# Gated cross-attention, then a gated top-two mixture-of-experts feed-forward layer

A Trainium2 kernel in Tile, and a series of changes to it. Each change is traced through the code, then its result is given.

The kernel compacts each memory to its unmasked rows, at most 64 per batch, or takes `long_way` when a memory has more. A loop over `s` pipelines 16 tiles of 128 tokens through attention scores, probabilities, values, routing and normalisation, and stores the centred rows, each with its scale, in `xc_d`. Each token is ranked in its two experts' lists by matmuls, and further matmuls enter it in the PSUM bank `table`, from which `read_table` derives the row lists `ids` and `gids`; the first `EARLY` tiles are read ahead of the rest. Each `step` then gathers, transposes, multiplies and scatters expert tiles, using slots of `xall` as a ring and adding the results into `out`. All engines run in the order of the code under `tc.manual_schedule`, and Tile derives the waits from what each instruction reads and writes, except among scatters that `free` puts in one group.

## The kernel

This version passes the check below.

~~~python
import math
from contextlib import ExitStack
import concourse.bass as bass
import concourse.tile as tile
from concourse import mybir
from concourse.masks import make_identity
from concourse._compat import with_exitstack
FP = mybir.dt.float32
I32 = mybir.dt.int32
U32 = mybir.dt.uint32
AF = mybir.ActivationFunctionType
ALU = mybir.AluOpType
AX = mybir.AxisListType
PSUM = bass.MemoryType.PSUM
DRAM = bass.MemoryType.DRAM
PE, DVE, ACT, POOL, SP = (getattr(mybir.EngineType, n) for n in ("PE", "DVE", "Activation", "Pool", "SP"))
P = 128
B, S, D, M = 8, 256, 512, 256
E, I = 8, 192
T = B * S
TT = S // P
NT = T // P
HC = D // P
MC = M // P
IH = I // 2
LT = T // P
LS = 4
NS = LS * E
ND = 2 * (LT - LS)
NQ = NS + ND
EARLY = 10
CV = 64
NP = B // 2
N0 = 4
E1 = E + 1
LG, NM, DW, RS, R2 = D, D + E, D + E1, D + E1 + 1, D + E1 + 2
XU = D + E1 + 3
XW = D + 64
EPS = 1e-5
SC = 1.0 / math.sqrt(D)
BIG = 1e30
@with_exitstack
def gated_xattn_moe(ctx: ExitStack, tc: tile.TileContext, x, xT, ctxn, ctxT, mask, maskT, g_x, g_f, wr, wgu, wd, out):
    nc = tc.nc
    const = ctx.enter_context(tc.tile_pool(name="const", bufs=1))
    wp = ctx.enter_context(tc.tile_pool(name="w", bufs=1))
    xp = ctx.enter_context(tc.tile_pool(name="x", bufs=1))
    cp = ctx.enter_context(tc.tile_pool(name="ctx", bufs=3))
    wk = ctx.enter_context(tc.tile_pool(name="work", bufs=1))
    sm_ = ctx.enter_context(tc.tile_pool(name="small", bufs=4))
    rt = ctx.enter_context(tc.tile_pool(name="route", bufs=1))
    ps = ctx.enter_context(tc.tile_pool(name="ps", bufs=8, space=PSUM))
    dr = ctx.enter_context(tc.tile_pool(name="dr", bufs=1, space=DRAM))
    apart = []
    def make(pool, size, tag, bufs, shape, name):
        if not apart:
            return pool.tile(shape, FP, tag=tag, bufs=bufs, name=name)
        key = "bank" if tag == "ps" else name.split("_")[0]
        if key not in apart[0]:
            apart[0][key] = pool.tile([P, size], FP, tag=tag, bufs=bufs, name=name)
        n = math.prod(shape[1:])
        v = apart[0][key][0:shape[0], 0:n]
        return v if len(shape) == 2 else v.rearrange("p (a b) -> p a b", a=shape[1])
    def row(shape, name):
        return make(wk, 512, "row", 12, shape, name)
    def half(shape, name):
        return make(wk, 256, "half", 8, shape, name)
    def chunks(shape, name):
        return make(wk, 512, "xT", 4, shape, name)
    def bank(shape, name):
        return make(ps, 512, "ps", 8, shape, name)
    ident = const.tile([P, P], FP, name="ident")
    make_identity(nc, ident)
    ones = const.tile([P, P], FP, name="ones")
    nc.gpsimd.memset(ones, 1.0)
    expo = const.tile([P, 1], FP, name="expo")
    nc.gpsimd.memset(expo, -0.5)
    warm = const.tile([P, 1], FP, name="warm")
    nc.scalar.activation(warm, expo, AF.Exp)
    slot = const.tile([P, CV], FP, name="slot")
    nc.gpsimd.iota(slot, pattern=[[1, CV]], base=0, channel_multiplier=0, allow_small_or_imprecise_dtypes=True)
    mval = const.tile([P, MC, P], FP, name="mval")
    nc.gpsimd.memset(mval, 0.0)
    nc.gpsimd.iota(mval[:, :, 0], pattern=[[P, MC]], base=0, channel_multiplier=1, allow_small_or_imprecise_dtypes=True)
    mk0 = const.tile([P, B, MC], FP, name="mk0")
    nc.gpsimd.memset(mk0, 0.0)
    goff = const.tile([P, NP], FP, name="goff")
    for h in range(2):
        nc.gpsimd.iota(goff[h * CV:(h + 1) * CV, :], pattern=[[2 * M, NP]], base=h * M, channel_multiplier=0,
                       allow_small_or_imprecise_dtypes=True)
    below = const.tile([P, P], FP, name="below")
    nc.gpsimd.affine_select(out=below, in_=ones, pattern=[[1, P]], compare_op=ALU.is_gt, fill=0.0,
                            base=0, channel_multiplier=-1)
    busy = const.tile([P, D], FP, name="busy")
    nc.gpsimd.memset(busy, 0.0)
    mk8 = const.tile([P, B, MC], maskT.dtype, name="mk8")
    nc.sync.dma_start(out=mk8, in_=maskT)
    xall = xp.tile([P, NT, D], FP, name="xall")
    xs = [xall[:, i, :] for i in range(NT)]
    xTs = []
    def load_x(lo, hi):
        nc.sync.dma_start(out=xall[:, lo:hi, :], in_=x[lo * P:hi * P, :].rearrange("(i p) d -> p i d", p=P))
    def load_batch(b):
        t = cp.tile([P, HC, S], FP, tag="xT", bufs=3, name=f"xT_{b}")
        nc.sync.dma_start(out=t, in_=xT[b])
        xTs.append(t)
    wr_sb = wp.tile([P, HC, E], FP, name="wr_sb")
    nc.sync.dma_start(out=wr_sb, in_=wr)
    gates = const.tile([P, 2], FP, name="gates")
    nc.sync.dma_start(out=gates[:, 0:1], in_=g_x.unsqueeze(0).broadcast_to([P, 1]))
    nc.sync.dma_start(out=gates[:, 1:2], in_=g_f.unsqueeze(0).broadcast_to([P, 1]))
    load_x(0, TT)
    load_batch(0)
    load_batch(1)
    tg = const.tile([P, 2], FP, name="tg")
    wrc = wp.tile([P, HC, P], FP, name="wrc")
    GU, DN = HC * 2 * I, 2 * D
    wgu_sb = wp.tile([P, E * GU], FP, name="wgu_sb")
    wd_sb = wp.tile([IH, E * DN], FP, name="wd_sb")
    def load_half(n):
        e, part = divmod(n, 2)
        if part == 0:
            nc.sync.dma_start(out=wgu_sb[:, e * GU:(e + 1) * GU], in_=wgu[:, e * GU:(e + 1) * GU])
        else:
            nc.sync.dma_start(out=wd_sb[:, e * DN:(e + 1) * DN], in_=wd[:, e * DN:(e + 1) * DN])
    xc_d = dr.tile([T + 1, XW], FP, name="xc_d")
    mx = rt.tile([P, NT, 8], FP, name="mx")
    ix = rt.tile([P, NT, 8], U32, name="ix")
    table = bank([P, P], "table")
    ecol = const.tile([P, 4, E], FP, name="ecol")
    lbase = const.tile([1, E], FP, name="lbase")
    ltile = const.tile([P, E], FP, name="ltile")
    lfull = const.tile([1, E], FP, name="lfull")
    bump = const.tile([1, E], FP, name="bump")
    pick = const.tile([P, NS], FP, name="pick")
    cols = const.tile([P, P], FP, name="cols")
    idt = const.tile([P, NT, 2], FP, name="idt")
    prow = const.tile([P, 1], FP, name="prow")
    spare = const.tile([P, NQ], FP, name="spare")
    rowe = const.tile([P, E], FP, name="rowe")
    qplace = const.tile([P, ND], FP, name="qplace")
    zero = const.tile([1, XW], FP, name="zero")
    xadd = const.tile([P, NT, E1], FP, name="xadd")
    prs = [[const.tile([P, 2, CV], FP, name=f"pr_{h}_{t}") for t in range(TT)] for h in range(2)]
    xrs = [wk.tile([P, TT, XW], FP, name=f"xr_{k}") for k in range(4)]
    marks = [rt.tile([P, P], FP, name=f"mark_{k}") for k in range(2)]
    sofar = [rt.tile([P, P], FP, name=f"sofar_{k}") for k in range(2)]
    cTs = [cp.tile([P, HC, P + E1], FP, name=f"cT_{k}", bufs=1) for k in range(2)]
    KEEP = {}
    spacer = const.tile([1, 1], FP, name="spacer")
    def stats(src, nm):
        st = sm_.tile([P, 6], FP, tag="st", name=f"st_{nm}")
        nc.vector.bn_stats(st, src)
        mv = sm_.tile([P, 2], FP, tag="mv", name=f"mv_{nm}")
        nc.vector.bn_aggr(mv, st)
        return mv
    def turned(src, nm):
        pt = bank([P, HC, P], f"pt_{nm}")
        for c in range(HC):
            nc.tensor.transpose(pt[:, c, :], src[:, c * P:(c + 1) * P], ident)
        dst = chunks([P, HC, P], f"xT_{nm}")
        nc.scalar.copy(dst, pt)
        return dst
    cnt = rt.tile([P, B], FP, name="cnt")
    vgt = rt.tile([P, B], FP, name="vgt")
    hide = rt.tile([P, B, CV], FP, name="hide")
    vcol = rt.tile([P, NP], FP, name="vcol")
    nvcol = rt.tile([P, NP], FP, name="nvcol")
    many = rt.tile([1, 1], I32, name="many")
    few = rt.tile([P, 1], FP, name="few")
    gid = rt.tile([P, NP], U32, name="gid")
    mpos = rt.tile([P, B, MC], FP, name="mpos")
    cns = [cp.tile([P, D], FP, name=f"cn_{p}", tag="cn", bufs=NP) for p in range(NP)]
    cws = {}
    pidx = bank([P, P + NP], "pidx")
    def m_find():
        mkf = rt.tile([P, B, MC], FP, name="mkf")
        nc.vector.tensor_copy(mkf, mk8)
        nc.vector.tensor_copy(mk0[:, :, 1], mkf[:, :, 0])
        nc.vector.tensor_scalar(mpos, mkf, -1000.0, 1000.0, ALU.mult, ALU.add)
        pm, pn = bank([P, B, MC], "pm"), bank([P, B, MC], "pn")
        nc.tensor.matmul(pm, lhsT=below, rhs=mkf, start=True, stop=False)
        nc.tensor.matmul(pm, lhsT=ones, rhs=mk0, start=False, stop=True)
        nc.tensor.matmul(pn, lhsT=ones, rhs=mkf, start=True, stop=True)
        nc.vector.tensor_tensor(mpos, mpos, pm, ALU.add)
        KEEP["pn"] = pn
    def m_hot(p):
        oh = sm_.tile([P, MC, 2, CV], FP, tag="oh", bufs=2, name=f"oh_{p}")
        nc.vector.tensor_tensor(oh, slot.unsqueeze(1).unsqueeze(1).broadcast_to([P, MC, 2, CV]),
                                mpos.rearrange("p (n h) c -> p n c h", h=2)[:, p].unsqueeze(3).broadcast_to([P, MC, 2, CV]),
                                ALU.is_equal)
        KEEP["oh", p] = oh
    def m_pick(p):
        n, oh = P if p else 1, KEEP.pop(("oh", p))
        for c in range(MC):
            nc.tensor.matmul(pidx[:, p:p + n], lhsT=oh[:, c].rearrange("p h v -> p (h v)"), rhs=mval[:, c, 0:n],
                             start=(c == 0), stop=(c == MC - 1))
    def m_fetch(p):
        nc.vector.tensor_tensor(gid[:, p:p + 1], pidx[:, p:p + 1], goff[:, p:p + 1], ALU.add)
        nc.gpsimd.indirect_dma_start(out=cns[p], out_offset=None, in_=ctxn.rearrange("b m d -> (b m) d"),
                                     in_offset=bass.IndirectOffsetOnAxis(ap=gid[:, p:p + 1], axis=0))
    def m_count():
        nc.vector.tensor_reduce(cnt, KEEP.pop("pn"), AX.X, ALU.add)
        most = rt.tile([P, 1], FP, name="most")
        nc.vector.tensor_reduce(most, cnt, AX.X, ALU.max)
        nc.vector.tensor_copy(many, most[0:1, :])
        KEEP["most"] = most
    def m_gates():
        nc.vector.tensor_scalar(few, KEEP["most"], float(CV), None, ALU.is_le)
        nc.vector.tensor_scalar(vgt, cnt, 1.0, few, ALU.min, ALU.mult)
        nc.vector.tensor_scalar(vgt, vgt, tg[:, 0:1], None, ALU.mult)
        pairs = vgt.rearrange("p (n h) -> p h n", h=2)
        for h in range(2):
            nc.vector.tensor_copy(vcol[h * CV:(h + 1) * CV, :], pairs[h * CV:(h + 1) * CV, h, :])
        nc.vector.tensor_scalar(nvcol, vcol, -1.0, None, ALU.mult)
    def r_centre():
        pw = bank([P, HC, E], "pw")
        nc.tensor.matmul(pw, lhsT=ones, rhs=wr_sb, start=True, stop=True)
        wm = rt.tile([P, E], FP, name="wm")
        nc.vector.tensor_reduce(wm, pw.rearrange("p c e -> p e c"), AX.X, ALU.add)
        nc.vector.scalar_tensor_tensor(wrc[:, :, 0:E], wm.unsqueeze(1).broadcast_to([P, HC, E]), -1.0 / D, wr_sb,
                                       ALU.mult, ALU.add)
        for t in cTs:
            nc.gpsimd.tensor_copy(t[:, :, P:P + E1], wrc[:, :, 0:E1])
    def m_mean(p):
        if p:
            KEEP["cmv", p] = stats(cns[p], f"c{p}")
        else:
            whole, total = row([P, D], "whole"), sm_.tile([P, 1], FP, name="total")
            nc.scalar.activation(whole, cns[p], AF.Copy, scale=1.0 / D, accum_out=total)
            KEEP["cmv", p] = total
    def m_centre(p):
        g = row([P, D], f"cc_{p}")
        nc.scalar.activation(g, cns[p], AF.Identity, bias=KEEP["cmv", p][:, 0:1], scale=-1.0)
        KEEP["cc", p] = g
    def m_turn(p):
        g = KEEP.pop(("cc", p))
        pt = bank([P, HC, P], f"pt_c{p}")
        for c in range(HC):
            nc.tensor.transpose(pt[:, c, :], g[:, c * P:(c + 1) * P], ident)
        nc.scalar.copy(cTs[p % 2][:, :, 0:P], pt)
    def m_route(p):
        pc = bank([P, P], f"pc_{p}")
        for c in range(HC):
            nc.tensor.matmul(pc, lhsT=cTs[p % 2][:, c, 0:P], rhs=wrc[:, c, :], start=(c == 0), stop=(c == HC - 1))
        cws[p] = sm_.tile([P, P], FP, tag="cw", bufs=2, name=f"cw_{p}")
        nc.scalar.activation(cws[p], pc, AF.Copy, scale=nvcol[:, p:p + 1])
        nc.scalar.activation(cws[p][:, E:E1], KEEP.pop(("cmv", p))[:, 0:1], AF.Copy, scale=nvcol[:, p:p + 1])
        nc.scalar.activation(cns[p], cns[p], AF.Copy, scale=vcol[:, p:p + 1])
    def m_hide(b):
        nc.gpsimd.tensor_scalar(hide[:, b, :], slot, cnt[:, b:b + 1], BIG, ALU.is_ge, ALU.mult)
    def long_way():
        cT = wgu_sb[:, 0:HC * M].rearrange("p (c m) -> p c m", c=HC)
        cn = wgu_sb[:, HC * M:HC * M + MC * D].rearrange("p (c d) -> p c d", c=MC)
        mk = rt.tile([P, M], mask.dtype, name="mk")
        one = {k: rt.tile([P, n], FP, name=k) for k, n in
               (("l_st", 6), ("l_mv", 2), ("l_rs", 1), ("l_vg", 1), ("l_nmx", 1), ("l_den", 1), ("l_ng", 1))}
        mv, rs, vg, nmx, den, ng = (one[k] for k in ("l_mv", "l_rs", "l_vg", "l_nmx", "l_den", "l_ng"))
        load_x(TT, NT)
        for b in range(B):
            nc.gpsimd.dma_start(out=mk, in_=mask[b:b + 1, :].broadcast_to([P, M]))
            nc.gpsimd.dma_start(out=cT, in_=ctxT[b])
            nc.gpsimd.dma_start(out=cn, in_=ctxn[b].rearrange("(c p) d -> p c d", p=P))
            neg = half([P, M], "ln")
            nc.vector.tensor_scalar(neg, mk, -1.0, BIG, ALU.add, ALU.mult)
            nc.vector.tensor_reduce(vg, mk, AX.X, ALU.max)
            nc.vector.tensor_mul(vg, vg, tg[:, 0:1])
            for i in range(b * TT, (b + 1) * TT):
                nc.vector.bn_stats(one["l_st"], xs[i])
                nc.vector.bn_aggr(mv, one["l_st"])
                nc.gpsimd.tensor_scalar(mv[:, 1:2], mv[:, 1:2], EPS, None, ALU.add)
                nc.gpsimd.tensor_tensor(rs, mv[:, 1:2], expo, ALU.pow)
                nc.gpsimd.tensor_tensor(ng, mv[:, 0:1], rs, ALU.mult)
                nc.gpsimd.tensor_scalar(ng, ng, -1.0, None, ALU.mult)
                xa = row([P, D], "lx")
                nc.scalar.activation(xa, xs[i], AF.Identity, bias=ng, scale=rs)
                xaT = turned(xa, "l")
                psc = bank([P, M], "psc_l")
                for c in range(HC):
                    nc.tensor.matmul(psc, lhsT=xaT[:, c, :], rhs=cT[:, c, :], start=(c == 0), stop=(c == HC - 1))
                sc = half([P, M], "ls")
                nc.vector.tensor_tensor_reduce(sc, psc, neg, -SC, BIG, ALU.add, ALU.min, nmx)
                pr = half([P, M], "lp")
                nc.scalar.activation(pr, sc, AF.Exp, bias=nmx, scale=-1.0, accum_out=den)
                nc.vector.reciprocal(den, den)
                nc.gpsimd.tensor_tensor(den, den, vg, ALU.mult)
                ppt = bank([P, MC, P], "ppt_l")
                for c in range(MC):
                    nc.tensor.transpose(ppt[:, c, :], pr[:, c * P:(c + 1) * P], ident)
                prT = half([P, MC, P], "lt")
                nc.scalar.copy(prT, ppt)
                pav = bank([P, D], "pav_l")
                for c in range(MC):
                    nc.tensor.matmul(pav, lhsT=prT[:, c, :], rhs=cn[:, c, :], start=(c == 0), stop=(c == MC - 1))
                more = row([P, D], "lm")
                nc.scalar.activation(more, pav, AF.Copy, scale=den)
                nc.vector.tensor_add(xs[i], xs[i], more)
                moreT = turned(more, "l")
                plg = bank([P, E1], "plg_l")
                for c in range(HC):
                    nc.tensor.matmul(plg, lhsT=moreT[:, c, :], rhs=wrc[:, c, 0:E1], start=(c == 0), stop=(c == HC - 1))
                nc.scalar.copy(xadd[:, i, :], plg)
    def a_stats(i):
        if i % 2 == 0:
            KEEP["mv", i // 2] = sm_.tile([P, 2, 2], FP, tag="mvp", bufs=3, name=f"mvp_{i}")
        st = sm_.tile([P, 6], FP, tag="st", name=f"st_{i}")
        nc.vector.bn_stats(st, xs[i])
        nc.vector.bn_aggr(KEEP["mv", i // 2][:, i % 2, :], st)
    def a_scale(k):
        var = KEEP.pop(("mv", k))[:, :, 1]
        nc.gpsimd.tensor_scalar(var, var, float(D), D * EPS, ALU.mult, ALU.add)
        rs = sm_.tile([P, 2], FP, tag="rs", bufs=3, name=f"rs_{k}")
        nc.gpsimd.tensor_tensor(rs, var, expo.broadcast_to([P, 2]), ALU.pow)
        KEEP["rs", k] = rs
    def a_scores(i):
        b, t = divmod(i, TT)
        p, h = divmod(b, 2)
        both = bank([P, P + E1], f"psc_{i}")
        for c in range(HC):
            nc.tensor.matmul(both, lhsT=xTs[b][:, c, t * P:(t + 1) * P], rhs=cTs[p % 2][:, c, :],
                             start=(c == 0), stop=(c == HC - 1))
        sc = sm_.tile([P, CV], FP, tag="sc", bufs=2, name=f"sc_{i}")
        top = sm_.tile([P, 1], FP, tag="top", name=f"top_{i}")
        nc.vector.tensor_tensor_reduce(sc, both[:, h * CV:(h + 1) * CV], hide[:, b, :],
                                       KEEP["rs", i // 2][:, i % 2:i % 2 + 1], 10 * BIG, ALU.add, ALU.min, top)
        den = sm_.tile([P, 1], FP, tag="den", name=f"den_{i}")
        nc.scalar.activation(prs[h][t][:, h, :], sc, AF.Exp, bias=top, scale=-1.0, accum_out=den)
        xw = sm_.tile([P, E1], FP, tag="xw", name=f"xw_{i}")
        nc.vector.tensor_add(xw, both[:, P:P + E1], xadd[:, i, :])
        KEEP["den", i], KEEP["xw", i] = den, xw
    def a_probs(i):
        b, t = divmod(i, TT)
        r = sm_.tile([P, 1], FP, tag="r", name=f"r_{i}")
        nc.vector.reciprocal(r, KEEP.pop(("den", i)))
        ppt = bank([P, 2 * P], f"ppt_{i}")
        nc.tensor.transpose(ppt[:, 0:P], prs[b % 2][t].rearrange("p h v -> p (h v)"), ident)
        prT = half([P, P], f"prT_{i}")
        nc.scalar.copy(prT, ppt[:, 0:P])
        KEEP["prT", i], KEEP["r", i], KEEP["ppt", i] = prT, r, ppt
    def a_values(i):
        p, k, t = i // TT // 2, i // 2, i % 2
        if t == 0:
            KEEP["xr", k] = xrs[k % 4]
        lg = KEEP["xr", k][:, t, LG:LG + E1]
        prT, r, pcw = KEEP.pop(("prT", i)), KEEP.pop(("r", i)), KEEP.pop(("ppt", i))[:, P:2 * P]
        nc.tensor.matmul(pcw, lhsT=prT, rhs=cws[p], start=True, stop=True, skip_group_check=True)
        pav = bank([P, D], f"pav_{i}")
        nc.tensor.matmul(pav, lhsT=prT, rhs=cns[p], start=True, stop=True)
        nc.vector.scalar_tensor_tensor(lg, pcw[:, 0:E1], r, KEEP.pop(("xw", i)), ALU.mult, ALU.add)
        nc.vector.max(mx[:, i, :], lg[:, 0:E])
        nc.vector.max_index(ix[:, i, :], mx[:, i, :], lg[:, 0:E])
        if i == NT - 1:
            f_mark(k)
        nc.vector.scalar_tensor_tensor(xs[i], pav, r, xs[i], ALU.mult, ALU.add)
    def f_centre(i):
        xr = KEEP["xr", i // 2][:, i % 2, :]
        nc.scalar.activation(xr[:, 0:D], xs[i], AF.Identity, bias=xr[:, NM:NM + 1])
    def f_square(i):
        xr = KEEP["xr", i // 2][:, i % 2, :]
        if i % 2 == 0:
            KEEP["ve", i // 2] = sm_.tile([P, 2], FP, tag="ve", bufs=3, name=f"ve_{i}")
        square = row([P, D], f"sq_{i}")
        nc.scalar.activation(square, xr[:, 0:D], AF.Square, scale=2.0 / math.sqrt(D),
                             accum_out=KEEP["ve", i // 2][:, i % 2:i % 2 + 1])
    def f_scale(k):
        ve = KEEP.pop(("ve", k))
        d = sm_.tile([P, 2], FP, tag="d", bufs=3, name=f"d_{k}")
        by = nc.vector if k == NT // 2 - 1 else nc.gpsimd
        by.tensor_scalar(ve, ve, 4.0 * EPS, None, ALU.add)
        nc.gpsimd.tensor_tensor(KEEP["xr", k][:, :, RS], ve, expo.broadcast_to([P, 2]), ALU.pow)
        by.tensor_sub(d, mx[:, 2 * k:2 * k + 2, 1], mx[:, 2 * k:2 * k + 2, 0])
        KEEP["d", k] = d
    def f_weigh(k):
        xr, d = KEEP.pop(("xr", k)), KEEP.pop(("d", k))
        for t in range(2):
            nc.scalar.activation(d[:, t:t + 1], d[:, t:t + 1], AF.Tanh, scale=xr[:, t, RS:RS + 1])
        nc.scalar.activation(xr[:, :, R2], xr[:, :, RS], AF.Square)
        nc.scalar.activation(xr[:, :, DW], d, AF.Copy, scale=tg[:, 1:2])
        nc.scalar.dma_start(out=xc_d[2 * k * P:2 * (k + 1) * P, :].rearrange("(t p) c -> p t c", p=P), in_=xr)
    def f_mark(k):
        hot = sm_.tile([P, 4, E], FP, tag="hot", bufs=2, name=f"hot_{k}")
        nc.vector.tensor_tensor(hot.rearrange("p (t k) e -> p t k e", t=2), ecol.rearrange("p (t k) e -> p t k e", t=2),
                                ix[:, 2 * k:2 * k + 2, 0:2].unsqueeze(3).broadcast_to([P, 2, 2, E]), ALU.is_equal)
        each = hot.rearrange("p (t k) e -> p t k e", t=2)
        m, a, b = marks[k % 2], sofar[k % 2], sofar[(k + 1) % 2]
        by = nc.vector if k >= NT // 2 - 2 else nc.gpsimd
        by.tensor_add(m[:, 0:2 * E].rearrange("p (t e) -> p t e", t=2), each[:, :, 0, :], each[:, :, 1, :])
        by.tensor_add(a[:, E:2 * E], a[:, 0:E], m[:, 0:E])
        by.tensor_add(b[:, 0:E], a[:, E:2 * E], m[:, E:2 * E])
        KEEP["hot", k] = hot
    def f_total(k):
        total = bank([P, P], f"total_{k}")
        nc.tensor.matmul(total, lhsT=ones, rhs=sofar[(k + 1) % 2], start=True, stop=True)
        KEEP["total"] = total
    def f_rank(k):
        rank = bank([P, P], f"rank_{k}")
        nc.tensor.matmul(rank, lhsT=below, rhs=marks[k % 2], start=True, stop=False)
        nc.tensor.matmul(rank, lhsT=ones, rhs=sofar[k % 2], start=False, stop=True)
        at = sm_.tile([P, 4, E], FP, tag="at", bufs=2, name=f"at_{k}")
        nc.vector.tensor_tensor(at.rearrange("p (t k) e -> p t k e", t=2),
                                KEEP.pop(("hot", k)).rearrange("p (t k) e -> p t k e", t=2),
                                rank[:, 0:2 * E].rearrange("p (t e) -> p t e", t=2).unsqueeze(2).broadcast_to([P, 2, 2, E]),
                                ALU.mult)
        pos = sm_.tile([P, 4], I32, tag="pos", bufs=2, name=f"pos_{k}")
        with nc.allow_low_precision(reason="whole numbers under 2 ** 16"):
            nc.vector.tensor_reduce(pos, at, AX.X, ALU.add)
        high = sm_.tile([P, 4], I32, tag="high", bufs=2, name=f"high_{k}")
        nc.vector.tensor_scalar(high, pos, 7, None, ALU.arith_shift_right)
        low = sm_.tile([P, 4], FP, tag="low", bufs=2, name=f"low_{k}")
        nc.vector.scalar_tensor_tensor(low, high, -float(P), pos, ALU.mult, ALU.add)
        last = k == NT // 2 - 1
        if last:
            f_scale(k)
        at_row, at_col = row([P, 4, P], f"ar_{k}"), row([P, 4, P], f"ac_{k}")
        nc.vector.tensor_tensor(at_row, cols.unsqueeze(1).broadcast_to([P, 4, P]), high.unsqueeze(2).broadcast_to([P, 4, P]),
                                ALU.is_equal)
        for n in range(4):
            i = 2 * k + n // 2
            by = nc.vector if k >= NT // 2 - 2 and n < 2 else nc.gpsimd
            by.tensor_scalar(at_col[:, n, :], cols, low[:, n:n + 1], idt[:, i, n % 2:n % 2 + 1], ALU.is_equal, ALU.mult)
        KEEP["at", k] = at_row, at_col
    def f_table(k):
        at_row, at_col = KEEP.pop(("at", k))
        for n in range(4):
            nc.tensor.matmul(table, lhsT=at_row[:, n, :], rhs=at_col[:, n, :], start=False, stop=True, skip_group_check=True)
    def f_close():
        nc.vector.tensor_tensor(bump, lfull, KEEP["total"][0:1, 0:E], ALU.subtract)
        nc.vector.tensor_scalar(bump, bump, 0.0, None, ALU.max)
        s = sofar[EARLY // 2 % 2][0:1, 0:E]
        nc.vector.tensor_add(s, s, bump)
    def free(inst, group):
        nc.gpsimd.memset(spacer, 0.0)
        inst = inst.ins
        tc.declare_no_dep(inst, group=group, reason="other rows")
        tc.add_to_no_dep_group(group, inst)
    def constants():
        nc.gpsimd.memset(wrc, 0.0)
        nc.gpsimd.memset(wrc[:, :, E:E1], -1.0 / D)
        nc.gpsimd.iota(lbase, pattern=[[T, E]], base=0, channel_multiplier=0, allow_small_or_imprecise_dtypes=True)
        nc.gpsimd.memset(xadd, 0.0)
        nc.gpsimd.memset(zero, 0.0)
        for h in range(2):
            for t in range(TT):
                nc.gpsimd.memset(prs[h][t], 0.0)
    def more_constants():
        any_ = dict(allow_small_or_imprecise_dtypes=True)
        nc.gpsimd.iota(ecol, pattern=[[0, 4], [1, E]], base=0, channel_multiplier=0, **any_)
        for t in marks + sofar:
            nc.gpsimd.memset(t, 0.0)
        nc.gpsimd.tensor_copy(sofar[0][0:1, 0:E], lbase)
        nc.gpsimd.iota(cols, pattern=[[1, P]], base=0, channel_multiplier=0, **any_)
        nc.gpsimd.iota(idt, pattern=[[P, NT], [-2 * T, 2]], base=-T, channel_multiplier=1, **any_)
        nc.gpsimd.iota(prow, pattern=[[0, 1]], base=0, channel_multiplier=1, **any_)
        nc.gpsimd.iota(spare, pattern=[[0, NQ]], base=0, channel_multiplier=1, **any_)
        nc.gpsimd.iota(spare[:, E:NS].rearrange("p (e n) -> p e n", e=E), pattern=[[0, E], [P, LS - 1]], base=P,
                       channel_multiplier=1, **any_)
        nc.gpsimd.tensor_scalar(lfull, lbase, float(P), None, ALU.add)
        nc.gpsimd.affine_select(out=pick[:, 0:E], in_=ones[:, 0:E], pattern=[[-LT, E]], compare_op=ALU.is_equal, fill=0.0,
                                base=0, channel_multiplier=1)
        nc.gpsimd.affine_select(out=pick[:, E:NS].rearrange("p (e n) -> p e n", e=E),
                                in_=ones[:, E:NS].rearrange("p (e n) -> p e n", e=E), pattern=[[-LT, E], [-1, LS - 1]],
                                compare_op=ALU.is_equal, fill=0.0, base=-1, channel_multiplier=1)
        for t in xrs:
            nc.gpsimd.memset(t[:, :, XU:XW], 0.0)
    def no_tokens():
        nc.gpsimd.dma_start(out=xc_d[T:T + 1, :], in_=zero)
    def last_constants():
        any_ = dict(allow_small_or_imprecise_dtypes=True)
        nc.gpsimd.iota(ltile, pattern=[[-LT, E]], base=-LS, channel_multiplier=0, **any_)
        nc.gpsimd.affine_select(out=rowe, in_=ones[:, 0:E], pattern=[[-LT, E]], compare_op=ALU.is_ge, fill=0.0,
                                base=0, channel_multiplier=1)
        nc.gpsimd.affine_select(out=rowe, in_=rowe, pattern=[[LT, E]], compare_op=ALU.is_gt, fill=0.0,
                                base=LT, channel_multiplier=-1)
        nc.gpsimd.iota(qplace, pattern=[[1, ND]], base=LS, channel_multiplier=-1, **any_)
        place = rt.tile([P, E], FP, name="place")
        nc.gpsimd.iota(place, pattern=[[LT, E]], base=0, channel_multiplier=0, **any_)
        nc.gpsimd.tensor_tensor(place, place, rowe, ALU.mult)
        KEEP["place"] = place
    def place_rows():
        first = rt.tile([P, 1], FP, name="first")
        nc.vector.tensor_reduce(first, KEEP.pop("place"), AX.X, ALU.add)
        inside = rt.tile([P, 1], FP, name="inside")
        nc.vector.tensor_sub(inside, prow, first)
        nc.vector.tensor_scalar(inside, inside, float(LS), 1000.0, ALU.is_lt, ALU.mult)
        nc.vector.tensor_scalar(qplace, qplace, first, inside, ALU.add, ALU.add)
    ids = rt.tile([P, NQ], U32, name="ids")
    gids = rt.tile([P, NQ], U32, name="gids")
    eqi = rt.tile([1, ND], I32, name="eqi")
    nt_i = rt.tile([1, 1], I32, name="nt_i")
    sel = rt.tile([P, ND], FP, name="sel")
    sign = rt.tile([P, NQ], FP, name="sign")
    mixed = rt.tile([P, 2, NQ], FP, name="mixed")
    end = rt.tile([P, E], FP, name="end")
    def numbers():
        u = rt.tile([P, E], I32, name="u")
        nc.vector.tensor_scalar(u, KEEP.pop("total")[:, 0:E], float(P - 1), None, ALU.add)
        nc.vector.tensor_scalar(u, u, 7, None, ALU.arith_shift_right)
        nti = rt.tile([P, E], FP, name="nti")
        nc.vector.tensor_tensor(nti, u, ltile, ALU.add)
        nc.vector.tensor_scalar(nti, nti, 0.0, None, ALU.max)
        nc.vector.tensor_tensor_scan(end, ones[:, 0:E], nti, 0.0, ALU.mult, ALU.add)
        nc.vector.tensor_sub(nti, end, nti)
        begin = rt.tile([P, 1], FP, name="begin")
        nc.vector.tensor_mul(nti, nti, rowe)
        nc.vector.tensor_reduce(begin, nti, AX.X, ALU.add)
        nc.vector.tensor_scalar(sel, qplace, begin, None, ALU.is_equal)
        past = row([P, ND * E], "past")[0:1].rearrange("o (q e) -> o q e", q=ND)
        nc.vector.tensor_tensor(past, end[0:1].unsqueeze(1).broadcast_to([1, ND, E]),
                                cols[0:1, 0:ND].unsqueeze(2).broadcast_to([1, ND, E]), ALU.is_le)
        pn = rt.tile([1, ND], FP, name="pn")
        nc.vector.tensor_reduce(pn, past, AX.X, ALU.add)
        nc.vector.tensor_scalar(eqi, pn, float(E - 1), None, ALU.min)
        nc.vector.tensor_copy(nt_i, end[0:1, E - 1:E])
    def take_table(nm):
        KEEP["tb"] = row([P, P], f"tb_{nm}")
        nc.scalar.copy(KEEP["tb"], table)
    def read_table(by, lo, hi):
        pid = bank([P, hi - lo], f"pid_{lo}")
        nc.tensor.matmul(pid, lhsT=KEEP["tb"], rhs=by, start=True, stop=True)
        a, b = mixed[:, 0, lo:hi], mixed[:, 1, lo:hi]
        nc.vector.scalar_tensor_tensor(a, pid, 0.0, spare[:, lo:hi], ALU.is_equal, ALU.mult)
        nc.vector.tensor_scalar(b, pid, -float(T) - 0.5, 2.0 * T, ALU.is_lt, ALU.mult)
        nc.vector.scalar_tensor_tensor(a, pid, float(T), a, ALU.add, ALU.add)
        nc.vector.tensor_tensor(ids[:, lo:hi], a, b, ALU.add)
        nc.vector.tensor_scalar(gids[:, lo:hi], ids[:, lo:hi], T if lo else EARLY * P - 1, None, ALU.min)
        nc.vector.tensor_scalar(sign[:, lo:hi], b, 1.0 / T, -1.0, ALU.mult, ALU.add)
    def x_store(k):
        nc.sync.dma_start(out=out[2 * k * P:2 * (k + 1) * P, :].rearrange("(i p) d -> p i d", p=P), in_=xall[:, 2 * k:2 * k + 2, :])
    def on(f, i, n=NT):
        if 0 <= i < n:
            f(i)
    KEEP["ring"], RING = 0, 12
    def gather(q):
        k = RING if apart else KEEP["ring"]
        g = xall.rearrange("p i d -> p (i d)")[:, k * XW:(k + 1) * XW]
        if not apart:
            KEEP["ring"] = (k + 1) % RING
        src = xc_d[0:EARLY * P, :] if q < E else xc_d[:, :]
        nc.gpsimd.indirect_dma_start(out=g, out_offset=None, in_=src,
                                     in_offset=bass.IndirectOffsetOnAxis(ap=gids[:, q:q + 1], axis=0))
        KEEP["xg", q] = g
    def turn(q):
        KEEP["xgT", q] = turned(KEEP["xg", q], f"g{q}")
    def span(w, at, n):
        return w[:, at:at + n] if isinstance(at, int) else w[:, bass.ds(at, n)]
    def gate_up(q):
        if q < NS:
            v = KEEP["own", q] = q if q < E else (q - E) // (LS - 1)
        else:
            v = nc.values_load(eqi[0:1, q - NS:q - NS + 1], engines=[PE], min_val=0, max_val=E - 1,
                               skip_runtime_bounds_check_because="a count of comparisons, at most E - 1")
        KEEP["v", q] = v
        xgT = KEEP.pop(("xgT", q))
        pgu = bank([P, 2 * I], f"pgu_{q}")
        for c in range(HC):
            nc.tensor.matmul(pgu, lhsT=xgT[:, c, :], rhs=span(wgu_sb, v * GU + c * 2 * I, 2 * I),
                             start=(c == 0), stop=(c == HC - 1))
        xg = KEEP["xg", q]
        th = half([P, I], f"th_{q}")
        nc.scalar.activation(th, pgu[:, 0:I], AF.Tanh, scale=xg[:, RS:RS + 1])
        nc.vector.scalar_tensor_tensor(th, th, 1.0, pgu[:, 0:I], ALU.add, ALU.mult)
        h = half([P, I], f"h_{q}")
        nc.vector.scalar_tensor_tensor(h, th, xg[:, R2:R2 + 1], pgu[:, I:2 * I], ALU.mult, ALU.mult)
        KEEP["h", q] = h
    def flip(q):
        h = KEEP.pop(("h", q))
        pht = bank([IH, 2, P], f"pht_{q}")
        for k in range(2):
            nc.tensor.transpose(pht[:, k, :], h[:, k * IH:(k + 1) * IH], ident)
        hT = half([IH, 2, P], f"hT_{q}")
        nc.vector.tensor_copy(hT, pht)
        KEEP["hT", q] = hT
    def down(q):
        hT, v = KEEP.pop(("hT", q)), KEEP.pop(("v", q))
        py = bank([P, D], f"py_{q}")
        for k in range(2):
            nc.tensor.matmul(py, lhsT=hT[:, k, :], rhs=span(wd_sb, v * DN + k * D, D),
                             start=(k == 0), stop=(k == 1))
        y, xg = row([P, D], f"y_{q}"), KEEP.pop(("xg", q))
        w = sm_.tile([P, 1], FP, tag="w", name=f"w_{q}")
        nc.vector.tensor_scalar(w, xg[:, DW:DW + 1], sign[:, q:q + 1], tg[:, 1:2], ALU.mult, ALU.add)
        nc.scalar.activation(y, py, AF.Copy, scale=w)
        inst = nc.gpsimd.indirect_dma_start(out=out[:, :], out_offset=bass.IndirectOffsetOnAxis(ap=ids[:, q:q + 1], axis=0),
                                            in_=y, in_offset=None, compute_op=ALU.add)
        if E - 1 <= q < NS:
            free(inst, f"e{KEEP['own', q]}")
    AHEAD = 6
    order = [*range(E - 1)]
    for e in range(E):
        if e == E - 1:
            order.append(e)
        order += [E + e * (LS - 1) + n for n in range(LS - 1)]
        if e in (1, 2, 3, 5)[:N0]:
            order.append(NS + sum(q >= NS for q in order))
    def at(f, s):
        if 0 <= s < len(order):
            f(order[s])
    KEEP["next"], KEEP["known"] = 0, E - 2
    def fetch(upto):
        while KEEP["next"] <= min(upto, KEEP["known"]):
            gather(order[KEEP["next"]])
            KEEP["next"] += 1
    def step(s):
        fetch(s + AHEAD)
        at(gate_up, s)
        at(flip, s - 1)
        at(turn, s + 2)
        at(down, s - 2)
    def more_tiles():
        v = nc.values_load(nt_i[0:1, 0:1], engines=[PE, DVE, ACT, POOL, SP], min_val=0, max_val=ND,
                           skip_runtime_bounds_check_because="tiles that the lists fill")
        with tc.If(v > N0):
            apart.append({})
            for q in range(NS + N0, NQ):
                for f in (gather, turn, gate_up, flip, down):
                    f(q)
            apart.clear()
    with tc.manual_schedule(engines={PE, DVE, ACT, POOL, SP}):
        tc.mark_branch_hint_location("long", engines=[PE])
        m_find()
        m_hot(0)
        m_pick(0)
        m_fetch(0)
        m_count()
        nc.scalar.activation(tg, gates, AF.Tanh)
        constants()
        a_stats(0)
        a_stats(1)
        a_scale(0)
        r_centre()
        m_hide(0)
        idle = bank([P, D], "idle")
        for n in range(3):
            nc.tensor.matmul(idle, lhsT=ones, rhs=busy, start=True, stop=True)
        v = nc.values_load(many[0:1, 0:1], engines=[PE, DVE, ACT, POOL, SP], min_val=0, max_val=M,
                           skip_runtime_bounds_check_because="rows of a memory")
        with tc.If(v > CV, label="long") as cmp:
            apart.append({})
            long_way()
        apart.clear()
        with cmp.Else():
            nc.scalar.copy(xs[TT][:, 0:1], cns[0][:, 0:1])
            load_x(TT, 2 * TT)
            load_x(2 * TT, NT // 2)
            load_x(NT // 2, NT)
        load_batch(2)
        m_mean(0)
        m_centre(0)
        m_turn(0)
        m_gates()
        for s in range(NT + 2):
            odd = s % 2
            p, part = divmod(s, 4)
            on(a_probs, s - 1)
            if s == EARLY + 2:
                f_close()
            on(f_centre, s - 2)
            if s:
                on(a_stats, s + 3)
                if not odd:
                    on(a_scale, (s + 2) // 2, NT // 2)
            if s != 1:
                on(a_scores, s)
            if s == 0:
                m_hot(1)
                m_hot(2)
                for b in range(1, B):
                    m_hide(b)
                more_constants()
                a_scores(1)
                m_route(0)
                m_pick(1)
                a_stats(2)
                m_fetch(1)
                a_stats(3)
                a_scale(1)
            if 1 <= s < NP - 1:
                m_pick(s + 1)
                m_fetch(s + 1)
                if s + 2 < NP:
                    m_hot(s + 2)
            if part == (2 if p else 3) and p + 1 < NP:
                m_centre(p + 1)
            on(f_square, s - 2)
            if odd:
                on(f_rank, (s - 3) // 2, NT // 2)
            if s == EARLY + 3:
                read_table(pick[:, 0:E], 0, E)
            on(a_values, s - 1)
            if s == NT:
                turn(order[0])
            if s == 1:
                nc.tensor.matmul(table, lhsT=ones[0:1, :], rhs=zero[:, 0:P], start=True, stop=True)
            if odd:
                on(f_weigh, (s - 5) // 2, NT // 2 - 1)
            else:
                on(f_scale, (s - 4) // 2, NT // 2 - 1)
                on(f_mark, (s - 2) // 2, NT // 2 - 1)
                on(f_table, (s - 4) // 2, NT // 2 - 1)
            if s == NT - 4:
                last_constants()
            if s == NT - 2:
                place_rows()
            if s == EARLY + 1:
                f_total(EARLY // 2 - 1)
            if s == EARLY + 2:
                take_table("early")
            if s == 3:
                no_tokens()
            if s == NT + 1:
                turn(order[1])
                f_weigh(NT // 2 - 1)
                step(0)
                f_table(NT // 2 - 1)
                take_table("all")
                step(1)
                read_table(pick[:, E:NS], E, NS)
                KEEP["known"] = len(order) - 1
                step(2)
                f_total(NT // 2 - 1)
                step(3)
                numbers()
                step(4)
                read_table(sel, NS, NQ)
            if part == (1 if p else 2) and p + 1 < NP:
                m_mean(p + 1)
            if part == 3 and p + 1 < NP:
                m_turn(p + 1)
            if part == 0 and 0 < p < NP:
                m_route(p)
            if not odd:
                on(x_store, (s - 2) // 2, NT // 2)
            if not odd and 3 <= (s + 4) // 2 < B:
                load_batch((s + 4) // 2)
            if 2 <= s < 2 + E:
                load_half(s - 2)
            if s == NT:
                for n in range(E, 2 * E):
                    load_half(n)
            if NT - 2 <= s <= NT:
                fetch(2 * (s - NT + 2) + 1)
        for n in range(5, len(order) + 2):
            step(n)
        more_tiles()
def kernel(x, ctx_2048, mask_BxS2_bk0, g_xattn, g_ffn, L0_ffn_w_router, L0_ffn_w_gate, L0_ffn_w_up, L0_ffn_w_down):
    import numpy as np
    import concourse.bacc as bacc
    from concourse.bass_utils import run_bass_kernel_spmd
    x, ctxn, mask, g_x, g_f, wr, wg, wu, wd = (np.asarray(a) for a in (
        x, ctx_2048, mask_BxS2_bk0, g_xattn, g_ffn, L0_ffn_w_router, L0_ffn_w_gate, L0_ffn_w_up, L0_ffn_w_down))
    c = np.ascontiguousarray
    wgu = np.concatenate([wg, wu], axis=1)
    arrays = {
        "x": c(x.reshape(T, D)),
        "xT": c(x.reshape(B, S, HC, P).transpose(0, 3, 2, 1)),
        "ctxn": c(ctxn),
        "ctxT": c(ctxn.reshape(B, M, HC, P).transpose(0, 3, 2, 1)),
        "mask": c(mask),
        "maskT": c(mask.reshape(B, MC, P).transpose(2, 0, 1)),
        "g_x": c(g_x),
        "g_f": c(g_f),
        "wr": c(wr.reshape(E, HC, P).transpose(2, 1, 0)),
        "wgu": c(wgu.reshape(E, 2 * I, HC, P).transpose(3, 0, 2, 1).reshape(P, E * HC * 2 * I)),
        "wd": c(wd.reshape(E, D, 2, IH).transpose(3, 0, 2, 1).reshape(IH, E * 2 * D)),
    }
    nc = bacc.Bacc("TRN2", target_bir_lowering=False, num_devices=1, dynamic_dma_scratch_size=2048)
    args = [nc.dram_tensor(k, a.shape, mybir.dt.from_np(a.dtype), kind="ExternalInput").ap() for k, a in arrays.items()]
    args.append(nc.dram_tensor("out", (T + LS * P, D), FP, kind="ExternalOutput").ap())
    with tile.TileContext(nc) as tc:
        gated_xattn_moe(tc, *args)
    r = run_bass_kernel_spmd(nc, [arrays], core_ids=[0])
    return r.results[0]["out"][:T].reshape(B, S, D)
~~~

## The check

Each version is built for the chip and then run in the instruction-level simulator with its race detector on. The run must end, and the outputs must be finite and agree with the reference within bounds. A version can fail by a data race (a PSUM bank conflict among them), a semaphore race, a deadlock, NaN or inf, wrong values, a read of memory that it has not written, or a refusal by the build. The simulator fills memory that was never written with NaN and refuses most reads of bytes that still belong to an earlier tile. Tile gives a tile its slot at its first write; tiles of one tag take their slots in the order in which the code first writes them, while other ready work may be reordered; a deadlock over slots is found when the kernel is built.

## Change 1, to the kernel above

~~~diff
--- before.py
+++ after.py
@@ -28,7 +28,7 @@
 NS = LS * E
 ND = 2 * (LT - LS)
 NQ = NS + ND
-EARLY = 10
+EARLY = 4
 CV = 64
 NP = B // 2
 N0 = 4
@@ -123,7 +123,7 @@
             nc.sync.dma_start(out=wgu_sb[:, e * GU:(e + 1) * GU], in_=wgu[:, e * GU:(e + 1) * GU])
         else:
             nc.sync.dma_start(out=wd_sb[:, e * DN:(e + 1) * DN], in_=wd[:, e * DN:(e + 1) * DN])
-    xc_d = dr.tile([T + 1, XW], FP, name="xc_d")
+    xc_d = dr.tile([T + P, XW], FP, name="xc_d")
     mx = rt.tile([P, NT, 8], FP, name="mx")
     ix = rt.tile([P, NT, 8], U32, name="ix")
     table = bank([P, P], "table")
@@ -308,7 +308,7 @@
         nc.vector.bn_aggr(KEEP["mv", i // 2][:, i % 2, :], st)
     def a_scale(k):
         var = KEEP.pop(("mv", k))[:, :, 1]
-        nc.gpsimd.tensor_scalar(var, var, float(D), D * EPS, ALU.mult, ALU.add)
+        nc.vector.tensor_scalar(var, var, float(D), D * EPS, ALU.mult, ALU.add)
         rs = sm_.tile([P, 2], FP, tag="rs", bufs=3, name=f"rs_{k}")
         nc.gpsimd.tensor_tensor(rs, var, expo.broadcast_to([P, 2]), ALU.pow)
         KEEP["rs", k] = rs
@@ -364,11 +364,10 @@
                              accum_out=KEEP["ve", i // 2][:, i % 2:i % 2 + 1])
     def f_scale(k):
         ve = KEEP.pop(("ve", k))
+        nc.vector.tensor_scalar(ve, ve, 4.0 * EPS, None, ALU.add)
         d = sm_.tile([P, 2], FP, tag="d", bufs=3, name=f"d_{k}")
-        by = nc.vector if k == NT // 2 - 1 else nc.gpsimd
-        by.tensor_scalar(ve, ve, 4.0 * EPS, None, ALU.add)
+        nc.vector.tensor_sub(d, mx[:, 2 * k:2 * k + 2, 1], mx[:, 2 * k:2 * k + 2, 0])
         nc.gpsimd.tensor_tensor(KEEP["xr", k][:, :, RS], ve, expo.broadcast_to([P, 2]), ALU.pow)
-        by.tensor_sub(d, mx[:, 2 * k:2 * k + 2, 1], mx[:, 2 * k:2 * k + 2, 0])
         KEEP["d", k] = d
     def f_weigh(k):
         xr, d = KEEP.pop(("xr", k)), KEEP.pop(("d", k))
@@ -383,8 +382,8 @@
                                 ix[:, 2 * k:2 * k + 2, 0:2].unsqueeze(3).broadcast_to([P, 2, 2, E]), ALU.is_equal)
         each = hot.rearrange("p (t k) e -> p t k e", t=2)
         m, a, b = marks[k % 2], sofar[k % 2], sofar[(k + 1) % 2]
-        by = nc.vector if k >= NT // 2 - 2 else nc.gpsimd
-        by.tensor_add(m[:, 0:2 * E].rearrange("p (t e) -> p t e", t=2), each[:, :, 0, :], each[:, :, 1, :])
+        nc.vector.tensor_add(m[:, 0:2 * E].rearrange("p (t e) -> p t e", t=2), each[:, :, 0, :], each[:, :, 1, :])
+        by = nc.vector if k == NT // 2 - 1 else nc.gpsimd
         by.tensor_add(a[:, E:2 * E], a[:, 0:E], m[:, 0:E])
         by.tensor_add(b[:, 0:E], a[:, E:2 * E], m[:, E:2 * E])
         KEEP["hot", k] = hot
@@ -464,6 +463,8 @@
             nc.gpsimd.memset(t[:, :, XU:XW], 0.0)
     def no_tokens():
         nc.gpsimd.dma_start(out=xc_d[T:T + 1, :], in_=zero)
+        for n in range(LS):
+            nc.sync.dma_start(out=out[T + n * P:T + (n + 1) * P, :], in_=busy)
     def last_constants():
         any_ = dict(allow_small_or_imprecise_dtypes=True)
         nc.gpsimd.iota(ltile, pattern=[[-LT, E]], base=-LS, channel_multiplier=0, **any_)
@@ -529,7 +530,7 @@
     def on(f, i, n=NT):
         if 0 <= i < n:
             f(i)
-    KEEP["ring"], RING = 0, 12
+    KEEP["ring"], RING = 0, 8
     def gather(q):
         k = RING if apart else KEEP["ring"]
         g = xall.rearrange("p i d -> p (i d)")[:, k * XW:(k + 1) * XW]
@@ -584,7 +585,7 @@
                                             in_=y, in_offset=None, compute_op=ALU.add)
         if E - 1 <= q < NS:
             free(inst, f"e{KEEP['own', q]}")
-    AHEAD = 6
+    AHEAD = 4
     order = [*range(E - 1)]
     for e in range(E):
         if e == E - 1:
@@ -595,13 +596,8 @@
     def at(f, s):
         if 0 <= s < len(order):
             f(order[s])
-    KEEP["next"], KEEP["known"] = 0, E - 2
-    def fetch(upto):
-        while KEEP["next"] <= min(upto, KEEP["known"]):
-            gather(order[KEEP["next"]])
-            KEEP["next"] += 1
     def step(s):
-        fetch(s + AHEAD)
+        at(gather, s + AHEAD)
         at(gate_up, s)
         at(flip, s - 1)
         at(turn, s + 2)
@@ -654,6 +650,9 @@
             on(a_probs, s - 1)
             if s == EARLY + 2:
                 f_close()
+            if s == NT - 1:
+                for n in range(2):
+                    gather(order[n])
             on(f_centre, s - 2)
             if s:
                 on(a_stats, s + 3)
@@ -679,8 +678,6 @@
                 m_fetch(s + 1)
                 if s + 2 < NP:
                     m_hot(s + 2)
-            if part == (2 if p else 3) and p + 1 < NP:
-                m_centre(p + 1)
             on(f_square, s - 2)
             if odd:
                 on(f_rank, (s - 3) // 2, NT // 2)
@@ -715,7 +712,6 @@
                 take_table("all")
                 step(1)
                 read_table(pick[:, E:NS], E, NS)
-                KEEP["known"] = len(order) - 1
                 step(2)
                 f_total(NT // 2 - 1)
                 step(3)
@@ -724,7 +720,8 @@
                 read_table(sel, NS, NQ)
             if part == (1 if p else 2) and p + 1 < NP:
                 m_mean(p + 1)
-            if part == 3 and p + 1 < NP:
+                m_centre(p + 1)
+            if part == (2 if p else 3) and p + 1 < NP:
                 m_turn(p + 1)
             if part == 0 and 0 < p < NP:
                 m_route(p)
@@ -734,11 +731,12 @@
                 load_batch((s + 4) // 2)
             if 2 <= s < 2 + E:
                 load_half(s - 2)
-            if s == NT:
-                for n in range(E, 2 * E):
-                    load_half(n)
-            if NT - 2 <= s <= NT:
-                fetch(2 * (s - NT + 2) + 1)
+            elif s >= NT - 2:
+                load_half(E + 2 * (s - NT + 2))
+                load_half(E + 2 * (s - NT + 2) + 1)
+            if s == NT - 1:
+                for n in range(2, AHEAD):
+                    gather(order[n])
         for n in range(5, len(order) + 2):
             step(n)
         more_tiles()
~~~

This change lowers `EARLY`, `RING` and `AHEAD`, enlarges `xc_d`, zeroes the spare rows of `out`, moves several small operations between engines, and re-times the gathers, the weight loads, `m_centre` and `m_turn`. Two things are to be checked: whether `f_total`, `f_close` and `take_table("early")` all see exactly the first `EARLY` tiles, and whether each `gather` follows the `read_table` that writes its `gids` column.

`on(f_mark, (s - 2) // 2, NT // 2 - 1)` marks pair k at s = 2k + 2. Pair 1, tiles 2 and 3, is marked at s = 4 and leaves its count in `sofar[0]`, which `f_total(1)` reads at s = 5. At s = 6 `f_close` adds `bump` to `sofar[0]`, above `f_mark(2)` in that iteration, so pair 2 is ranked on top of it at s = 7. `f_table(1)` runs at s = 6 above `take_table("early")`, and `f_table(2)` at s = 8. All three see exactly tiles 0 to 3.

`read_table(pick[:, 0:E], 0, E)` fills `gids` columns 0 to 7 at s = 7, and `f_weigh(1)` stores the last of the 512 early rows there. Positions 0 to 3 of `order` are gathered at s = 15, and 4, 5 and 6 in `step(0)` to `step(2)`, all with q below 7. Columns 8 to 31 are written ahead of `step(2)`; q = 8 is gathered in `step(3)`. Column 32 is written after `step(4)` and used in `step(9)`. Position s + 4 reuses the ring slot of position s - 4, whose `down` ran in step s - 2.

Verdict: it passes the check.

Result: the version passed the check.

## Change 2, to the kernel above

~~~diff
--- before.py
+++ after.py
@@ -383,7 +383,7 @@
                                 ix[:, 2 * k:2 * k + 2, 0:2].unsqueeze(3).broadcast_to([P, 2, 2, E]), ALU.is_equal)
         each = hot.rearrange("p (t k) e -> p t k e", t=2)
         m, a, b = marks[k % 2], sofar[k % 2], sofar[(k + 1) % 2]
-        by = nc.vector if k >= NT // 2 - 2 else nc.gpsimd
+        by = nc.vector if k == NT // 2 - 1 else nc.gpsimd
         by.tensor_add(m[:, 0:2 * E].rearrange("p (t e) -> p t e", t=2), each[:, :, 0, :], each[:, :, 1, :])
         by.tensor_add(a[:, E:2 * E], a[:, 0:E], m[:, 0:E])
         by.tensor_add(b[:, 0:E], a[:, E:2 * E], m[:, E:2 * E])
@@ -464,6 +464,8 @@
             nc.gpsimd.memset(t[:, :, XU:XW], 0.0)
     def no_tokens():
         nc.gpsimd.dma_start(out=xc_d[T:T + 1, :], in_=zero)
+        for n in range(LS):
+            nc.sync.dma_start(out=out[T + n * P:T + (n + 1) * P, :], in_=busy)
     def last_constants():
         any_ = dict(allow_small_or_imprecise_dtypes=True)
         nc.gpsimd.iota(ltile, pattern=[[-LT, E]], base=-LS, channel_multiplier=0, **any_)
@@ -529,7 +531,7 @@
     def on(f, i, n=NT):
         if 0 <= i < n:
             f(i)
-    KEEP["ring"], RING = 0, 12
+    KEEP["ring"], RING = 0, 8
     def gather(q):
         k = RING if apart else KEEP["ring"]
         g = xall.rearrange("p i d -> p (i d)")[:, k * XW:(k + 1) * XW]
@@ -584,7 +586,7 @@
                                             in_=y, in_offset=None, compute_op=ALU.add)
         if E - 1 <= q < NS:
             free(inst, f"e{KEEP['own', q]}")
-    AHEAD = 6
+    AHEAD = 4
     order = [*range(E - 1)]
     for e in range(E):
         if e == E - 1:
@@ -595,13 +597,8 @@
     def at(f, s):
         if 0 <= s < len(order):
             f(order[s])
-    KEEP["next"], KEEP["known"] = 0, E - 2
-    def fetch(upto):
-        while KEEP["next"] <= min(upto, KEEP["known"]):
-            gather(order[KEEP["next"]])
-            KEEP["next"] += 1
     def step(s):
-        fetch(s + AHEAD)
+        at(gather, s + AHEAD)
         at(gate_up, s)
         at(flip, s - 1)
         at(turn, s + 2)
@@ -654,6 +651,9 @@
             on(a_probs, s - 1)
             if s == EARLY + 2:
                 f_close()
+            if s in (NT - 2, NT - 1):
+                for n in range(2):
+                    gather(order[2 * (s - NT + 2) + n])
             on(f_centre, s - 2)
             if s:
                 on(a_stats, s + 3)
@@ -679,8 +679,6 @@
                 m_fetch(s + 1)
                 if s + 2 < NP:
                     m_hot(s + 2)
-            if part == (2 if p else 3) and p + 1 < NP:
-                m_centre(p + 1)
             on(f_square, s - 2)
             if odd:
                 on(f_rank, (s - 3) // 2, NT // 2)
@@ -715,7 +713,6 @@
                 take_table("all")
                 step(1)
                 read_table(pick[:, E:NS], E, NS)
-                KEEP["known"] = len(order) - 1
                 step(2)
                 f_total(NT // 2 - 1)
                 step(3)
@@ -724,7 +721,8 @@
                 read_table(sel, NS, NQ)
             if part == (1 if p else 2) and p + 1 < NP:
                 m_mean(p + 1)
-            if part == 3 and p + 1 < NP:
+                m_centre(p + 1)
+            if part == (2 if p else 3) and p + 1 < NP:
                 m_turn(p + 1)
             if part == 0 and 0 < p < NP:
                 m_route(p)
@@ -737,8 +735,6 @@
             if s == NT:
                 for n in range(E, 2 * E):
                     load_half(n)
-            if NT - 2 <= s <= NT:
-                fetch(2 * (s - NT + 2) + 1)
         for n in range(5, len(order) + 2):
             step(n)
         more_tiles()
~~~

This change replaces `fetch` with direct `gather` calls, lowers `RING` and `AHEAD`, zeroes the spare rows of `out`, moves one `f_mark` to another engine, and runs `m_centre` and `m_turn` earlier. Two things are to be checked: whether each `gather` follows the `read_table` that writes its `gids` column, and whether `m_turn` overwrites a `cTs` buffer only after its last `a_scores` and `m_route`.

`read_table(pick[:, 0:E], 0, E)` runs at s = 13 and writes `gids` columns 0 to 7; `f_weigh(4)` stores the last of the 1280 early rows of `xc_d` in that iteration. Positions 0 and 1 of `order` are gathered at s = 14, 2 and 3 at s = 15, and step s takes position s + 4. `step(0)` to `step(2)` therefore gather q = 4, 5 and 6, from early columns. Columns 8 to 31 are written ahead of `step(2)`, and `step(3)` is the first to use one, q = 8. Columns 32 on are written after `step(4)`, and q = 32, at position 13, is gathered in `step(9)`. With `RING` 8, position s + 4 reuses the slot of position s - 4, whose `down` ran in step s - 2.

`m_turn(1)` runs at s = 3 and fills columns of `cTs[1]` that no pair has used. `m_turn(2)` at s = 6 rewrites `cTs[0]`, whose last readers are `a_scores(3)` at s = 3 and `m_route(0)` at s = 0. `m_turn(3)` at s = 10 rewrites `cTs[1]`, last read by `a_scores(7)` at s = 7 and `m_route(1)` at s = 4. Each is preceded by its `m_centre`, at s = 2, 5 and 9.

Verdict: it passes the check.

Result: the version passed the check.

## Change 3, on top of change 1

~~~diff
--- before.py
+++ after.py
@@ -136,7 +136,6 @@
     cols = const.tile([P, P], FP, name="cols")
     idt = const.tile([P, NT, 2], FP, name="idt")
     prow = const.tile([P, 1], FP, name="prow")
-    spare = const.tile([P, NQ], FP, name="spare")
     rowe = const.tile([P, E], FP, name="rowe")
     qplace = const.tile([P, ND], FP, name="qplace")
     zero = const.tile([1, XW], FP, name="zero")
@@ -450,9 +449,6 @@
         nc.gpsimd.iota(cols, pattern=[[1, P]], base=0, channel_multiplier=0, **any_)
         nc.gpsimd.iota(idt, pattern=[[P, NT], [-2 * T, 2]], base=-T, channel_multiplier=1, **any_)
         nc.gpsimd.iota(prow, pattern=[[0, 1]], base=0, channel_multiplier=1, **any_)
-        nc.gpsimd.iota(spare, pattern=[[0, NQ]], base=0, channel_multiplier=1, **any_)
-        nc.gpsimd.iota(spare[:, E:NS].rearrange("p (e n) -> p e n", e=E), pattern=[[0, E], [P, LS - 1]], base=P,
-                       channel_multiplier=1, **any_)
         nc.gpsimd.tensor_scalar(lfull, lbase, float(P), None, ALU.add)
         nc.gpsimd.affine_select(out=pick[:, 0:E], in_=ones[:, 0:E], pattern=[[-LT, E]], compare_op=ALU.is_equal, fill=0.0,
                                 base=0, channel_multiplier=1)
@@ -462,9 +458,9 @@
         for t in xrs:
             nc.gpsimd.memset(t[:, :, XU:XW], 0.0)
     def no_tokens():
-        nc.gpsimd.dma_start(out=xc_d[T:T + 1, :], in_=zero)
-        for n in range(LS):
-            nc.sync.dma_start(out=out[T + n * P:T + (n + 1) * P, :], in_=busy)
+        nc.gpsimd.dma_start(out=xc_d[T:T + P, 0:D], in_=busy)
+        nc.gpsimd.dma_start(out=xc_d[T:T + P, D:XW], in_=busy[:, 0:XW - D])
+        nc.gpsimd.dma_start(out=out[T:T + P, :], in_=busy)
     def last_constants():
         any_ = dict(allow_small_or_imprecise_dtypes=True)
         nc.gpsimd.iota(ltile, pattern=[[-LT, E]], base=-LS, channel_multiplier=0, **any_)
@@ -485,7 +481,7 @@
         nc.vector.tensor_scalar(inside, inside, float(LS), 1000.0, ALU.is_lt, ALU.mult)
         nc.vector.tensor_scalar(qplace, qplace, first, inside, ALU.add, ALU.add)
     ids = rt.tile([P, NQ], U32, name="ids")
-    gids = rt.tile([P, NQ], U32, name="gids")
+    gids = rt.tile([P, E], U32, name="gids")
     eqi = rt.tile([1, ND], I32, name="eqi")
     nt_i = rt.tile([1, 1], I32, name="nt_i")
     sel = rt.tile([P, ND], FP, name="sel")
@@ -519,11 +515,12 @@
         pid = bank([P, hi - lo], f"pid_{lo}")
         nc.tensor.matmul(pid, lhsT=KEEP["tb"], rhs=by, start=True, stop=True)
         a, b = mixed[:, 0, lo:hi], mixed[:, 1, lo:hi]
-        nc.vector.scalar_tensor_tensor(a, pid, 0.0, spare[:, lo:hi], ALU.is_equal, ALU.mult)
+        nc.vector.tensor_scalar(a, pid, 0.0, prow, ALU.is_equal, ALU.mult)
         nc.vector.tensor_scalar(b, pid, -float(T) - 0.5, 2.0 * T, ALU.is_lt, ALU.mult)
         nc.vector.scalar_tensor_tensor(a, pid, float(T), a, ALU.add, ALU.add)
         nc.vector.tensor_tensor(ids[:, lo:hi], a, b, ALU.add)
-        nc.vector.tensor_scalar(gids[:, lo:hi], ids[:, lo:hi], T if lo else EARLY * P - 1, None, ALU.min)
+        if lo == 0:
+            nc.vector.tensor_scalar(gids, ids[:, lo:hi], EARLY * P - 1, None, ALU.min)
         nc.vector.tensor_scalar(sign[:, lo:hi], b, 1.0 / T, -1.0, ALU.mult, ALU.add)
     def x_store(k):
         nc.sync.dma_start(out=out[2 * k * P:2 * (k + 1) * P, :].rearrange("(i p) d -> p i d", p=P), in_=xall[:, 2 * k:2 * k + 2, :])
@@ -536,9 +533,9 @@
         g = xall.rearrange("p i d -> p (i d)")[:, k * XW:(k + 1) * XW]
         if not apart:
             KEEP["ring"] = (k + 1) % RING
-        src = xc_d[0:EARLY * P, :] if q < E else xc_d[:, :]
+        src, at = (xc_d[0:EARLY * P, :], gids) if q < E else (xc_d[:, :], ids)
         nc.gpsimd.indirect_dma_start(out=g, out_offset=None, in_=src,
-                                     in_offset=bass.IndirectOffsetOnAxis(ap=gids[:, q:q + 1], axis=0))
+                                     in_offset=bass.IndirectOffsetOnAxis(ap=at[:, q:q + 1], axis=0))
         KEEP["xg", q] = g
     def turn(q):
         KEEP["xgT", q] = turned(KEEP["xg", q], f"g{q}")
@@ -763,7 +760,7 @@
     }
     nc = bacc.Bacc("TRN2", target_bir_lowering=False, num_devices=1, dynamic_dma_scratch_size=2048)
     args = [nc.dram_tensor(k, a.shape, mybir.dt.from_np(a.dtype), kind="ExternalInput").ap() for k, a in arrays.items()]
-    args.append(nc.dram_tensor("out", (T + LS * P, D), FP, kind="ExternalOutput").ap())
+    args.append(nc.dram_tensor("out", (T + P, D), FP, kind="ExternalOutput").ap())
     with tile.TileContext(nc) as tc:
         gated_xattn_moe(tc, *args)
     r = run_bass_kernel_spmd(nc, [arrays], core_ids=[0])
~~~

This change removes `spare`, gives unfilled list entries the row T plus `prow`, indexes later gathers by `ids`, zeroes P spare rows of `xc_d`, and shrinks `out` to T + P rows. Two things are to be checked: whether scatters that `free` places in one group touch disjoint rows of `out`, and whether every `xc_d` row that `ids` can name is written before its `gather`.

`free` puts the scatters of q = 7, 29, 30 and 31 in the one group `e7`, so Tile draws no wait among them. An empty table entry now gives `a` the value `prow` in every column, and `ids` becomes T + p whichever tile the column belongs to. Tile 7 holds only tokens of the first four tiles, because `f_close` starts later ones at slot 128 or beyond; tile 31 holds slots 384 to 511. Where list 7 leaves both part-filled, both name row T + 127 at partition 127. The group is not disjoint.

`xc_d` has T + P rows, `ids` reaches T + 127, and `no_tokens` writes all 576 columns of rows T to T + 127 at s = 3, ahead of every gather by `ids`. That place holds.

Both scatters use `compute_op=ALU.add`, so each reads its row of `out` and writes it back. The Trainium skill's DMA page says one queue does not order two DMAs; only a completion wait does, and tile 31's scatter has none on tile 7's. `[:T]` drops these rows, so a chip's result would be unharmed, but the read races with the write.

Verdict: it fails with a data race.

Result: the version failed with a data race.

~~~text
RaceCondition: Single-core race (core 0)
READ(out) without proper synchronization with prior op WRITE(out) that updates DMASW3_49 to 208, but this READ only waited on DMASW3_49 >= 192. Both are SDMA packets (numbered per (queue, engine) ring, over the whole run, in the order their producers registered them): prior is packet #75 on SWDGE queue 0 (qPoolDynamic) engine 8; current is packet #78 on SWDGE queue 0 (qPoolDynamic) engine 8: same ring (engine 8), but no packet from #75 up to (not including) #78 carries DMB, and a bit on the later packet itself orders nothing before it. Remedy: DMB on the earlier packet (or one between them) if [cut]
[cut]
~~~

## Change 4, on top of change 1

~~~diff
--- before.py
+++ after.py
@@ -123,7 +123,7 @@
             nc.sync.dma_start(out=wgu_sb[:, e * GU:(e + 1) * GU], in_=wgu[:, e * GU:(e + 1) * GU])
         else:
             nc.sync.dma_start(out=wd_sb[:, e * DN:(e + 1) * DN], in_=wd[:, e * DN:(e + 1) * DN])
-    xc_d = dr.tile([T + P, XW], FP, name="xc_d")
+    xc_d = dr.tile([T + 1, XW], FP, name="xc_d")
     mx = rt.tile([P, NT, 8], FP, name="mx")
     ix = rt.tile([P, NT, 8], U32, name="ix")
     table = bank([P, P], "table")
@@ -364,10 +364,11 @@
                              accum_out=KEEP["ve", i // 2][:, i % 2:i % 2 + 1])
     def f_scale(k):
         ve = KEEP.pop(("ve", k))
-        nc.vector.tensor_scalar(ve, ve, 4.0 * EPS, None, ALU.add)
         d = sm_.tile([P, 2], FP, tag="d", bufs=3, name=f"d_{k}")
-        nc.vector.tensor_sub(d, mx[:, 2 * k:2 * k + 2, 1], mx[:, 2 * k:2 * k + 2, 0])
+        by = nc.vector if k == NT // 2 - 1 else nc.gpsimd
+        by.tensor_scalar(ve, ve, 4.0 * EPS, None, ALU.add)
         nc.gpsimd.tensor_tensor(KEEP["xr", k][:, :, RS], ve, expo.broadcast_to([P, 2]), ALU.pow)
+        by.tensor_sub(d, mx[:, 2 * k:2 * k + 2, 1], mx[:, 2 * k:2 * k + 2, 0])
         KEEP["d", k] = d
     def f_weigh(k):
         xr, d = KEEP.pop(("xr", k)), KEEP.pop(("d", k))
~~~

This change shrinks `xc_d` to T + 1 rows and moves the addition on `ve` and the subtraction into `d` in `f_scale` to GpSimd for all but the last pair. Two things are to be checked: whether `gids` never names a row of `xc_d` past T, and whether `ve` and `mx` are complete when `f_scale` reads them and `d` is complete before `f_weigh`.

`gids` is written only in `read_table`, as a minimum: columns 0 to 7 with `EARLY * P - 1`, which is 511, and all later columns with T, which is 2048. Rows T + 1 and up occur only in `ids`, which addresses the T + 512 rows of `out`. Row T is the last of the T + 1 rows, and `no_tokens` fills it from `zero` at s = 3, before any gather. No index passes the end.

For pairs 0 to 6 `f_scale(k)` runs at s = 2k + 4. `f_square` fills the two columns of `ve` at s = 2k + 2 and 2k + 3, and `a_values` writes the two rows of `mx` at s = 2k + 1 and 2k + 2. Tile makes GpSimd wait for those ACT and DVE writes. The addition and the `ALU.pow` act on the same partitions, and Tile makes the `ALU.pow` wait for the addition's write to `ve`. `f_weigh(k)` reads `d` on ACT at s = 2k + 5, behind Tile's wait. Pair 7 stays on DVE inside `f_rank(7)`, below `f_square(15)` and above `f_weigh(7)`. Both inputs and `d` are complete.

Verdict: it passes the check.

Result: the version passed the check.

## Change 5, to the kernel above

~~~diff
--- before.py
+++ after.py
@@ -595,13 +595,8 @@
     def at(f, s):
         if 0 <= s < len(order):
             f(order[s])
-    KEEP["next"], KEEP["known"] = 0, E - 2
-    def fetch(upto):
-        while KEEP["next"] <= min(upto, KEEP["known"]):
-            gather(order[KEEP["next"]])
-            KEEP["next"] += 1
     def step(s):
-        fetch(s + AHEAD)
+        at(gather, s + AHEAD)
         at(gate_up, s)
         at(flip, s - 1)
         at(turn, s + 2)
@@ -715,7 +710,6 @@
                 take_table("all")
                 step(1)
                 read_table(pick[:, E:NS], E, NS)
-                KEEP["known"] = len(order) - 1
                 step(2)
                 f_total(NT // 2 - 1)
                 step(3)
@@ -738,7 +732,8 @@
                 for n in range(E, 2 * E):
                     load_half(n)
             if NT - 2 <= s <= NT:
-                fetch(2 * (s - NT + 2) + 1)
+                for n in range(2):
+                    gather(order[2 * (s - NT + 2) + n])
         for n in range(5, len(order) + 2):
             step(n)
         more_tiles()
~~~

This change removes `fetch` and its `KEEP["next"]` and `KEEP["known"]` bookkeeping, and issues each `gather` directly, two per iteration near the end of the loop and then `AHEAD` positions ahead in `step`. Two things are to be checked: whether every `gather` in `step` follows the `read_table` that writes its `gids` column, and whether each entry of `order` is gathered exactly once before its `turn`.

`step(s)` opens with `at(gather, s + AHEAD)`, and `AHEAD` is 6. `order` begins with 0 to 6, and position 7 is `E + e * (LS - 1) + n` with e = n = 0, which is q = 8. In iteration s = 17 `step(0)` gathers position 6, q = 6, whose column was written at s = 13. `step(1)` gathers position 7 and so reads `gids[:, 8:9]`. The only writer of columns 8 to 31 is `read_table(pick[:, E:NS], E, NS)`, on the line after `step(1)`. The removed `KEEP["known"]`, E - 2 = 6, kept position 7 back until that line had been traced.

The loop gathers positions 0 to 5 at s = 14, 15 and 16, and step s gathers position s + 6 up to 35, so each entry is gathered once. `turn` of that position comes four steps later. The count and the order against `turn` hold.

In straight code Tile does not make a read wait for a write that comes after it in the code, and column 8 has no write before this read. The indirect DMA of `step(1)` therefore takes its row numbers from a column of `gids` that has not been written yet.

Verdict: it reads memory that it has not written, or goes out of bounds.

Result: the version read memory that it had not written, or went out of bounds.

~~~text
RuntimeError: Attempt to read data for sbuf tensor gids_171 (id: 71) accessed memory that's uninitialized
~~~
